# A change to a kernel

A Trainium2 kernel in raw Bass. Each change is traced through the code before it is run; then its result is given, and at the end why.

## The inputs

From the reference program:

~~~python
kernel_name = 'mk_cond_resid_d4_seqx_r2_62f061'
~~~

The reference program's inputs, by name, type and shape:

~~~text
x: float32 [2, 2048, 512]
cond_1024: float32 [2, 512]
L0_cond_Wx: float32 [512, 512]
L0_cond_Wh: float32 [512, 512]
L0_cond_b: float32 [512]
L2_cond_W_ih: float32 [512, 512]
L2_cond_W_hh: float32 [512, 512]
L2_cond_b_ih: float32 [512]
L2_cond_b_hh: float32 [512]
L3_cond_Wz: float32 [1024, 512]
L3_cond_bz: float32 [512]
L3_cond_Wr: float32 [1024, 512]
L3_cond_br: float32 [512]
L3_cond_Wh: float32 [1024, 512]
L3_cond_bh: float32 [512]
L3_cond_Wp: float32 [512, 512]
L3_cond_bp: float32 [512]
~~~

## The kernel

This version passes the check below. Parts that the changes do not touch are left out, as marked.

~~~python
import concourse.bass as bass
from concourse import mybir
from contextlib import ExitStack
B, T, D = 2, 2048, 512
P = 128
QUAD = 32
NJ = P // QUAD
KT = D // P
STEPS = QUAD // B
# ... lines 10 to 16 stand in the diff
GATE_PIECES = ((0, PROP), (PROP, HALF), (HALF, STEPS))
KH = KT // 2
W = P // 2
PARTS = 3
SPLIT_OPS = (2 * PARTS - 1) * KT
def cond_resid_kernel(nc, xT, condT, w_rnn_x, w_rnn_h, b_rnn, w_ih, w_hh, b_ih, b_hh,
                      w_rc_x, w_z_x, w_r_h, w_z_h, w_c_h, b_rcz, w_p, b_p, rnn_spill, gates_spill, out):
# ... lines 24 to 27 left out
    with ctx:
        def sb(name, *free, dtype=fp32):
            return ctx.enter_context(nc.sbuf_tensor(name, [P, *free], dtype))[:]
        def sem(name):
            return ctx.enter_context(nc.semaphore(name))
        def piece_sems(name):
            return [sem(name + "_low"), sem(name + "_high")]
        rnn_x = sb("rnn_x", KT, D)
        rnn_h = sb("rnn_h", KT, NJ, P)
        rnn_h_parts = sb("rnn_h_parts", KT, NJ, PARTS, P, dtype=bf16)
        z_h_parts = sb("z_h_parts", KT, NJ, PARTS, P, dtype=bf16)
        ih = sb("ih", KT, D)
        hh = sb("hh", KT, D)
        rcz_x = sb("rcz_x", KT, NJ, 3 * P)
        r_h = sb("r_h", KT, D)
        z_h = sb("z_h", KT, NJ, P)
        c_h = sb("c_h", KT, D)
# ... lines 45 to 52 stand in the diff
        zeros = sb("zeros", QUAD)
        cond = sb("cond", KT, B)
        ones = sb("ones", QUAD)
        x_next = sb("x_next", KT, ROWS)
        x_mid = sb("x_mid", KT, ROWS)
        rnn_hist = sb("rnn_hist", KT, ROWS)
        rnn_rows = sb("rnn_rows", P)
        gates_rows = sb("gates_rows", 3, P)
        rnn_seeds = sb("rnn_seeds", STEPS, P)
        gates_seeds = sb("gates_seeds", STEPS, 3, P)
        x1 = sb("x1", KT, ROWS)
        qx = sb("qx", KT, ROWS)
        qx_half = sb("qx_half", 2, ROWS)
        qx_sum = sb("qx_sum", ROWS)
        logit = sb("logit", ROWS)
        top = sb("top", STEPS)
        shifted = sb("shifted", ROWS)
        expd = sb("expd", ROWS)
        denom = sb("denom", STEPS)
        inv = sb("inv", STEPS)
        weight = sb("weight", ROWS)
        weight1 = sb("weight1", ROWS)
        x2 = sb("x2", KT, ROWS)
        mid_T = sb("mid_T", KT, ROWS)
# ... lines 77 to 82 stand in the diff
        h_term_T = sb("h_term_T", KT, QUAD)
        l_state, l_pre = sb("l_state", KT, PARTS, B), sb("l_pre", KT, B)
        l_T, z_T = sb("l_T", KT, QUAD), sb("z_T", KT, QUAD)
        r_tanh, z_tanh = sb("r_tanh", KT, B), sb("z_tanh", KT, B)
        z_pre = sb("z_pre", KT, B)
# ... lines 88 to 92 left out
        def part(h, q, k=slice(0, KT)):
            k0, k1 = (k.start, k.stop) if isinstance(k, slice) else (k, k + 1)
            first = B * SCAN * k0 + SCAN - 1 + q
            words = h[:, first:first + B * SCAN * (k1 - k0) - SCAN + 1:SCAN]
            return words.rearrange("p (k b) -> p k b", b=B) if isinstance(k, slice) else words
# ... lines 98 to 109 left out
        ps_z, ps_l, ps_mid, ps_p = (bank(n) for n in ("ps_z", "ps_l", "ps_mid", "ps_p"))
# ... lines 111 to 115 left out
        logits_at, rnn_in_at = slice(0, ROWS), slice(3 * P, 4 * P)
        loaded_rnn, loaded_ih, loaded_gru = sem("loaded_rnn"), sem("loaded_ih"), sem("loaded_gru")
        x_next_loaded, x_mid_loaded, stored = sem("x_next_loaded"), sem("x_mid_loaded"), sem("stored")
        banks_clear, banks_open, ones_set, states_set = sem("banks_clear"), sem("banks_open"), sem("ones_set"), sem("states_set")
        h_term_product, h_term_T_done = sem("h_term_product"), sem("h_term_T_done")
        h_term_a_done, h_term_ready = sem("h_term_a_done"), sem("h_term_ready")
        l_seeded, l_product, l_T_done, l_pre_done, l_tanh_done = (
            sem(n) for n in ("l_seeded", "l_product", "l_T_done", "l_pre_done", "l_tanh_done"))
        l_state_done, l_rest_done, l_ready = sem("l_state_done"), sem("l_rest_done"), sem("l_ready")
        cond_split, rnn_weight_parts = sem("cond_split"), sem("rnn_weight_parts")
        c_weights_halved = sem("c_weights_halved")
        loaded_z, z_weight_parts = sem("loaded_z"), sem("z_weight_parts")
        h_rest_done, h_parts_ready, z_pre_done = sem("h_rest_done"), sem("h_parts_ready"), sem("z_pre_done")
        r_seeded, r_product = sem("r_seeded"), piece_sems("r_product")
        r_T_done, r_tanh_done = piece_sems("r_T_done"), piece_sems("r_tanh_done")
        z_seeded, z_product, z_T_done, z_tanh_done = (sem(n) for n in ("z_seeded", "z_product", "z_T_done", "z_tanh_done"))
        c_seeded, c_product = sem("c_seeded"), piece_sems("c_product")
        c_T_done = piece_sems("c_T_done")
        c_and_kept_done, c_tanh_high_done = sem("c_and_kept_done"), sem("c_tanh_high_done")
        rh_ready = piece_sems("rh_ready")
        state_ready, h_pre_ready = piece_sems("state_ready"), piece_sems("h_pre_ready")
        p_seeded, p_product, p_T_done = sem("p_seeded"), sem("p_product"), sem("p_T_done")
        x1_done, qx_done, qx_half_done, qx_sum_done = (sem(n) for n in ("x1_done", "qx_done", "qx_half_done", "qx_sum_done"))
        logit_product, logit_done, top_done, shifted_done = (sem(n) for n in ("logit_product", "logit_done", "top_done", "shifted_done"))
# ... lines 140 to 148 stand in the diff
        gates_fetched = [sem("gates_fetched_%d" % first) for first, _ in GATE_PIECES]
        y_ready, x3_ready = sem("y_ready"), sem("x3_ready")
        def after(engine, semaphore, count):
            if not isinstance(count, int) or count > 0:
                engine.wait_ge(semaphore, count)
        def running(i):
# ... lines 155 to 160 stand in the diff
            return not isinstance(i, int) or LAG <= i + 1 < CHUNKS + LAG
        def group(i, u):
            return GROUPS * (i - LAG) + u // PROP + 1
        def scanned(i, t, u):
            if u % PROP == PROP - 1:
                return h_pre, h_pre_ready, group(i, u)
            return h_odd if u % 2 else h_even, state_ready, t + AHEAD + 1
        def entering(u):
            return h_even if u % 2 else h_odd
        def rnn_behind(i, u):
            return not isinstance(i, int) or 0 < STEPS * i + u <= STEPS * CHUNKS
        def last_step(i, u):
            return isinstance(i, int) and i == CHUNKS + LAG - 1 and u == STEPS - 1
        def rnn_runs(i, u):
            return not isinstance(i, int) or STEPS * i + u < STEPS * CHUNKS
        def all_iterations(engine, iteration):
# ... lines 177 to 180 left out
            for i in range(CHUNKS - 2, CHUNKS + LAG):
# ... lines 182 to 185 left out
        def _(sp):
            sp.dma_start(x_next[:, :, :], xT[0, :, :, :]).then_inc(x_next_loaded, 16)
            for tile, dram in ((rnn_x, w_rnn_x), (bias_rnn, b_rnn), (cond, condT), (rnn_h.rearrange("p k j n -> p k (j n)"), w_rnn_h)):
                sp.dma_start(tile, dram).then_inc(loaded_rnn, 16)
            sp.dma_start(x_mid[:, :, :], xT[0, :, :, :]).then_inc(x_mid_loaded, 16)
            for tile, dram in ((hh, w_hh), (bias_ih, b_ih), (bias_hh, b_hh), (ih, w_ih)):
                sp.dma_start(tile, dram).then_inc(loaded_ih, 16)
            def spill_rnn(chunk):
                sp.wait_ge(rnn_rows_done, chunk + 1)
                for half in range(2):
                    after(sp, rnn_fetched[half], 16 * B * chunk)
# ... lines 197 to 214 stand in the diff
                                     gates_spill.rearrange("(j t b) g n -> j t b g n", j=NJ, b=B)[:, steps, b, gates, :])\
# ... lines 216 to 222 stand in the diff
            sp.dma_start(z_h.rearrange("p k j n -> p k (j n)"), w_z_h).then_inc(loaded_z, 16)
            for tile, dram in ((rcz_x[:, :, :, 0:2 * P], w_rc_x), (rcz_x[:, :, :, 2 * P:3 * P], w_z_x.rearrange("p k (j n) -> p k j n", j=NJ)), (bias_rcz, b_rcz), (bias_p, b_p), (r_h, w_r_h), (c_h, w_c_h), (prop_w, w_p)):
# ... lines 225 to 253 stand in the diff
            all_iterations(sp, iteration)
            sp.wait_ge(stored, 16 * CHUNKS)
        @block.gpsimd
        def _(pool):
            tt = nc.gpsimd.tensor_tensor
            nc.gpsimd.memset(ones[:, :], 1.0).then_inc(ones_set, 1)
# ... lines 260 to 265 stand in the diff
            tt(h_term_a[:, :, :], h_term_T[:, :, 0:B], bias_hh[:, :].unsqueeze(2).to_broadcast([P, KT, B]), ALU.add).then_inc(h_term_a_done, 1)
            pool.wait_ge(h_term_a_done, 1)
            tt(h_term[:, :, :], h_term_a[:, :, :], bias_ih[:, :].unsqueeze(2).to_broadcast([P, KT, B]), ALU.add).then_inc(h_term_ready, 1)
            pool.wait_ge(h_term_ready, 1)
            for k in range(KT):
                last = tt(h_rep[:, k, :].rearrange("p (t b) -> p t b", b=B), zeros[:, :].rearrange("p (t b) -> p t b", b=B),
                          h_term[:, k, :].unsqueeze(1).to_broadcast([P, STEPS, B]), ALU.add)
            last.then_inc(h_rep_ready, 1)
            def output(i, u):
                t = STEPS * (i - LAG) + u
# ... lines 276 to 278 left out
                tt(y[:, :, rows], x3[:, :, rows], part(h, 0), ALU.add).then_inc(y_ready, 1)
            def split(i, u):
                t = STEPS * i + u
                pool.wait_ge(l_state_done, t + 1)
                tt(l_state[:, :, 1, :], l_state[:, :, 0, :], top_halves(l_state[:, :, 0, :]), ALU.subtract).then_inc(l_rest_done, 1)
# ... lines 284 to 286 left out
                tt(l_state[:, :, 2, :], l_state[:, :, 1, :], top_halves(l_state[:, :, 1, :]), ALU.subtract).then_inc(l_ready, 1)
            def by_step(tile):
                return tile.rearrange("p (t b) -> p t b", b=B)
            def iteration(i):
                rnn, mid, gru, proj = running(i)
                if gru:
                    after(pool, stored, 16 * (i - LAG))
                for u in range(STEPS):
                    if gru and u > 0:
                        output(i, u - 1)
                    if mid and u == 5:
                        pool.wait_ge(expd_done, i)
                        tt(denom[:, :], by_step(expd[:, :])[:, :, 0], by_step(expd[:, :])[:, :, 1], ALU.add).then_inc(denom_done, 1)
                    if rnn_behind(i, u):
                        split(i, u - 1)
                    if mid and u == 0:
                        pool.wait_ge(l_tanh_done, STEPS * i)
                        pool.wait_ge(x_mid_loaded, 16 * i)
                        tt(x1[:, :, :], x_mid[:, :, :], rnn_hist[:, :, :], ALU.add).then_inc(x1_done, 1)
                    if mid and u == 1:
                        pool.wait_ge(x1_done, i)
                        for k in range(KT):
                            last = tt(by_step(qx[:, k, :]), by_step(x1[:, k, :]), cond[:, k, :].unsqueeze(1).to_broadcast([P, STEPS, B]), ALU.mult)
                        last.then_inc(qx_done, 1)
                    if mid and u == 2:
                        pool.wait_ge(qx_done, i)
                        tt(qx_half[:, :, :], qx[:, 0:2, :], qx[:, 2:4, :], ALU.add).then_inc(qx_half_done, 1)
                        pool.wait_ge(qx_half_done, i)
                        tt(qx_sum[:, :], qx_half[:, 0, :], qx_half[:, 1, :], ALU.add).then_inc(qx_sum_done, 1)
                    if mid and u == 4:
                        pool.wait_ge(top_done, i)
                        tt(by_step(shifted[:, :]), by_step(logit[:, :]), top[:, :].unsqueeze(2).to_broadcast([P, STEPS, B]),
                           ALU.subtract).then_inc(shifted_done, 1)
                    if mid and u == 5:
                        pool.wait_ge(inv_done, i)
                        tt(by_step(weight[:, :]), by_step(expd[:, :]), inv[:, :].unsqueeze(2).to_broadcast([P, STEPS, B]),
                           ALU.mult).then_inc(weight_done, 1)
                        pool.wait_ge(weight_done, i)
                        tt(weight1[:, :], weight[:, :], ones[:, :], ALU.add).then_inc(weight1_done, 1)
                        pool.wait_ge(weight1_done, i)
                        tt(x2[:, :, :], x1[:, :, :], weight1[:, :].unsqueeze(1).to_broadcast([P, KT, ROWS]), ALU.mult).then_inc(x2_done, 1)
                    if mid and u == 9:
                        pool.wait_ge(mid_tanh_done, i)
                        tt(x3_new[:, :, :], x2[:, :, :], mid_tanh[:, :, :], ALU.add).then_inc(x3_new_done, 1)
# ... lines 331 to 339 stand in the diff
            def product(psum, rows, stationary, weights, width=P, seeded=False):
                for k in range(KT):
                    for j in range(NJ):
                        last = nc.tensor.matmul(psum[QUAD * j:QUAD * j + rows, 0:width], stationary(k), weights(k, j),
                                                start=(k == 0 and not seeded), stop=(k == KT - 1), skip_group_check=seeded)
                return last
            def seeded_product(psum, stationary, w, tiles):
                for k in tiles:
                    for j in range(NJ):
                        last = nc.tensor.matmul(psum[QUAD * j:QUAD * j + B, 0:P], stationary(k), w[:, k, P * j:P * (j + 1)],
                                                start=False, stop=(k == KT - 1), skip_group_check=True)
                return last
            def product_in_parts(psum, state_parts, w_parts, tiles=range(KT)):
                for k in tiles:
                    for q in range(PARTS):
                        for j in range(NJ):
                            last = nc.tensor.matmul(psum[QUAD * j:QUAD * j + PARTS * B, 0:P], state_parts(k), w_parts[:, k, j, q, :],
                                                    start=False, stop=(k == KT - 1 and q == PARTS - 1), skip_group_check=True)
                return last
            def halved_product(pair, at, stationary, w, ready, count, done, early=((0, 0), (0, 1), (1, 0))):
                def piece(k, n):
                    for j in range(NJ):
                        last = nc.tensor.matmul(pair[QUAD * j:QUAD * j + B, n, at:at + W], stationary(k), w[:, k, P * j + W * n:P * j + W * (n + 1)],
                                                start=False, stop=(k == KT - 1), skip_group_check=True)
                    return last
                pe.wait_ge(ready[0], count)
                for k, n in early:
                    piece(k, n)
                pe.wait_ge(ready[1], count)
                for n in range(2):
                    for k in range(KT):
                        if (k, n) not in early:
                            last = piece(k, n)
                    last.then_inc(done[n], 1)
            def open_bank(psum):
                for j in range(NJ):
                    last = nc.tensor.matmul(psum[QUAD * j:QUAD * (j + 1), 0:P], zeros[:, :], rnn_x[:, 0, 0:P], start=True, stop=True)
# ... lines 377 to 407 stand in the diff
                pe.wait_ge(mid_seeded, i)
                product(ps_mid, ROWS, lambda k: x2[:, k, :], columns(ih), seeded=True).then_inc(mid_product, 1)
# ... lines 410 to 416 stand in the diff
                if gru:
                    h = entering(u)
                    halved_product(ps_r, R_AT, lambda k: part(h, 0, k), r_h, state_ready, t, r_product)
                    pe.wait_ge(h_parts_ready, t)
                    product_in_parts(ps_z, lambda k: state_columns(h, k), z_h_parts).then_inc(z_product, 1)
                    halved_product(ps_c, C_AT, lambda k: rh[:, k, :], c_h, rh_ready, t, c_product)
                if rnn:
                    if not gru:
                        pe.wait_ge(l_seeded, t + 1)
                    after(pe, l_ready, t)
                    state = lambda k: rows_of(top_halves(l_state[:, k, :, :]))
                    product_in_parts(ps_l, state, rnn_h_parts, range(0, 1))
                    if advance is not None:
                        advance()
                    product_in_parts(ps_l, state, rnn_h_parts, range(1, KT)).then_inc(l_product, 1)
                elif advance is not None:
                    advance()
            def propagation(g):
                for n, k in enumerate(PIECES):
                    pe.wait_ge(h_pre_ready[n], g)
                    last = seeded_product(ps_p, lambda k: part(h_pre, 0, k), prop_w, range(k.start, k.stop))
                last.then_inc(p_product, 1)
            for i in range(LAG):
                if i == 1:
                    pe.wait_ge(loaded_gru, 16 * 7)
                for u in range(STEPS):
# ... lines 443 to 464 stand in the diff
                pe.reg_add(even, even, 2)
                pe.reg_add(odd, odd, 2)
            def pair_of_steps(rnn):
                step(rnn, True, even, 0)
                step(rnn, True, odd, 1, two_steps_on)
            def next_group():
# ... lines 471 to 477 stand in the diff
                    return "chunks_" + name + "_" + part
                def arm(part):
                    return nc.body(label(part), valid_engines=[pe.engine])
                pe.addr_align(256, offset=0, max_nops=0)
                pe.br(label("pair"))
                with arm("pair"):
                    pair_of_steps(rnn)
                    pe.br_lt(even, stop, on_true=label("pair"), on_false=label("group"))
                with arm("group"):
                    propagation(groups)
                    pe.br_lt(even, after_mid, on_true=label("early"), on_false=label("late"))
# ... lines 489 to 495 stand in the diff
                    project_mid(chunk)
                    next_group()
                    pe.br(label("pair"))
                with arm("late"):
                    pe.br_lt(even, after_gates, on_true=label("gates"), on_false=label("last"))
                with arm("gates"):
                    project_gates(chunk)
# ... lines 503 to 510 stand in the diff
                nc.switch_bb(label("done"))
            def last_chunk():
                pe.br("tail_pair")
                with nc.body("tail_pair", valid_engines=[pe.engine]):
                    pair_of_steps(False)
                    pe.br_lt(even, stop, on_true="tail_pair", on_false="tail_group")
                with nc.body("tail_group", valid_engines=[pe.engine]):
                    propagation(groups)
                    next_group()
                    pe.br_lt(even, STEPS * (CHUNKS + LAG) - PROP, on_true="tail_pair", on_false="tail_end")
# ... lines 521 to 527 stand in the diff
        @block.vector
        def _(dve):
            tt = nc.vector.tensor_tensor
            for psum in (ps_r[:, 0, :], ps_r[:, 1, :], ps_z, ps_c[:, 0, :], ps_c[:, 1, :], ps_l, ps_mid, ps_p):
                last = nc.vector.memset(psum[:, :], 0.0)
            last.then_inc(banks_clear, 1)
# ... lines 534 to 537 left out
            for n, k in enumerate(((0, KH), (KH, KT))):
                nc.vector.memset(rh[:, k[0]:k[1], :], 0.0).then_inc(rh_ready[n], AHEAD - 1)
            for h in (h_even, h_odd):
                last = nc.vector.memset(part(h, 2), 0.0)
            last.then_inc(h_parts_ready, AHEAD - 1)
# ... lines 543 to 545 left out
            def transpose_piece(n, product, pair, at, pieces, T_done, count):
                dve.wait_ge(product[n], count)
                nc.vector.transpose(pieces[n].rearrange("p k r -> p (k r)"), pair[:, n, at:at + W]).then_inc(T_done[n], 1)
            def flat(tile):
                return tile.rearrange("p k r -> p (k r)")
            def rnn_input_rows(chunk):
                dve.wait_ge(rnn_in_product, chunk + 1)
                after(dve, rnn_spilled, 16 * chunk)
                tt(rnn_rows[:, :], ps_mid[:, rnn_in_at], bias_rnn[:, :], ALU.add).then_inc(rnn_rows_done, 1)
            dve.wait_ge(loaded_rnn, 16 * 4)
            rnn_input_rows(0)
            for n, k in enumerate(PIECES):
                nc.vector.tensor_copy(part(h_odd, 0, k), cond[:, k, :]).then_inc(state_ready[n], AHEAD)
            nc.vector.tensor_copy(l_state[:, :, 0, :], cond[:, :, :]).then_inc(cond_split, 1)
            dve.wait_ge(cond_split, 1)
            tt(l_state[:, :, 1, :], l_state[:, :, 0, :], top_halves(l_state[:, :, 0, :]), ALU.subtract).then_inc(cond_split, 1)
            dve.wait_ge(cond_split, 2)
            tt(l_state[:, :, 2, :], l_state[:, :, 1, :], top_halves(l_state[:, :, 1, :]), ALU.subtract).then_inc(states_set, 1)
            def split_weights(w, w_parts, done, ops):
                for n in ops:
                    stage, k = n // KT, n % KT
                    after(dve, done, n - KT + 1)
                    if stage % 2 == 0:
                        nc.vector.tensor_copy(w_parts[:, k, :, stage // 2, :], w[:, k, :, :]).then_inc(done, 1)
                    else:
                        tt(w[:, k, :, :], w[:, k, :, :], w_parts[:, k, :, stage // 2, :], ALU.subtract).then_inc(done, 1)
# ... lines 572 to 578 stand in the diff
                transposed(flat(l_T[:, :, :]), ps_l).then_inc(l_T_done, 1)
            def summed_parts(tile, rows):
                return nc.vector.tensor_reduce(tile[:, :, :], rows, mybir.AxisListType.X, ALU.add)
            def rnn_pre(i, u):
                dve.wait_ge(l_T_done, STEPS * i + u + 1)
                summed_parts(l_pre, l_T[:, :, 0:PARTS * B].rearrange("p k (q b) -> p k b q", b=B)).then_inc(l_pre_done, 1)
            def split_state(i, u):
                t = STEPS * (i - LAG) + u
                h = entering(u)
                dve.wait_ge(state_ready[1], t + AHEAD)
                after(dve, y_ready, t - 1)
                tt(part(h, 1), part(h, 0), part_top(h, 0), ALU.subtract).then_inc(h_rest_done, 1)
# ... lines 591 to 593 left out
                tt(part(h, 2), part(h, 1), part_top(h, 1), ALU.subtract).then_inc(h_parts_ready, 1)
            def iteration(i):
                rnn, mid, gru, proj = running(i)
                for u in range(STEPS):
                    t = STEPS * (i - LAG) + u
                    if gru:
                        split_state(i, u)
                    if rnn_behind(i, u) and not gru:
                        rnn_T(i, u - 1)
                        rnn_pre(i, u - 1)
                    if gru:
                        transpose_piece(0, r_product, ps_r, R_AT, r_T, r_T_done, t + 1)
                        if rnn_behind(i, u):
                            rnn_pre(i, u - 1)
                        transpose_piece(1, r_product, ps_r, R_AT, r_T, r_T_done, t + 1)
                        for n, k in enumerate(PIECES):
                            dve.wait_ge(r_tanh_done[n], t + 1)
                            nc.vector.scalar_tensor_tensor(rh[:, k, :], r_tanh[:, k, :], 1.0, part(entering(u), 0, k), ALU.add, ALU.mult).then_inc(rh_ready[n], 1)
                        dve.wait_ge(z_product, t + 1)
                        transposed(flat(z_T[:, :, :]), ps_z).then_inc(z_T_done, 1)
# ... lines 614 to 620 stand in the diff
                        dve.wait_ge(mid_product, i)
                        transposed(flat(mid_T[:, :, :]), ps_mid).then_inc(mid_T_done, 1)
                    if mid and u == 4:
                        dve.wait_ge(logit_done, i)
                        pair = logit[:, :].rearrange("p (t b) -> p t b", b=B)
                        tt(top[:, :], pair[:, :, 0], pair[:, :, 1], ALU.max).then_inc(top_done, 1)
                    if mid and u == 5:
                        dve.wait_ge(denom_done, i)
                        nc.vector.reciprocal(inv[:, :], denom[:, :]).then_inc(inv_done, 1)
                    if gru:
                        transpose_piece(0, c_product, ps_c, C_AT, c_T, c_T_done, t + 1)
                        dve.wait_ge(z_tanh_done, t + 1)
                        nc.vector.scalar_tensor_tensor(scan_add[:, :, :, 1], z_tanh[:, :, :], 1.0, part(entering(u), 0), ALU.add, ALU.mult).then_inc(c_and_kept_done, 1)
                        transpose_piece(1, c_product, ps_c, C_AT, c_T, c_T_done, t + 1)
                        h, ready, _ = scanned(i, t, u)
                        for n, k in enumerate(PIECES):
# ... lines 637 to 640 left out
                            nc.vector.tensor_tensor_scan(scan_row(h, k),
                                                         scan_mul[:, k, :, :].rearrange("p k b s -> p (k b s)"),
                                                         scan_add[:, k, :, :].rearrange("p k b s -> p (k b s)"),
                                                         0.0, ALU.mult, ALU.add).then_inc(ready[n], 1)
# ... lines 645 to 656 left out
        def _(act):
            def seed(psum, rows):
                return nc.scalar.activation(psum[:, 0:P], rows, ACT.Copy)
            def seed_pair(pair, at, rows):
                return nc.scalar.activation(pair[:, :, at:at + W], rows.rearrange("p (h n) -> p h n", h=2), ACT.Copy)
            def seed_rnn(i, u):
# ... lines 663 to 665 left out
                seed(ps_l, rnn_seeds[:, u, :]).then_inc(l_seeded, 1)
            def seed_gate(i, u, gate, psum, T_done, seeded):
                for piece, (first, _) in enumerate(GATE_PIECES):
                    if u == first:
                        act.wait_ge(gates_fetched[piece], 16 * 2 * B * (i - LAG + 1))
                after(act, T_done, STEPS * (i - LAG) + u)
                if gate == 2:
                    seed(psum, gates_seeds[:, u, gate, :]).then_inc(seeded, 1)
                else:
                    seed_pair(psum, R_AT if gate == 0 else C_AT, gates_seeds[:, u, gate, :]).then_inc(seeded, 1)
            def seed_next_gate(i, u, gate, psum, T_done, seeded):
                if u < STEPS - 1:
                    seed_gate(i, u + 1, gate, psum, T_done, seeded)
                elif next_gru(i):
                    seed_gate(i + 1, 0, gate, psum, T_done, seeded)
            def rnn_state(i, u):
                act.wait_ge(l_pre_done, STEPS * i + u + 1)
                nc.scalar.activation(l_state[:, :, 0, :], l_pre[:, :, :], ACT.Tanh).then_inc(l_state_done, 1)
            def rnn_tanh(i, u):
# ... lines 685 to 691 stand in the diff
                for u in range(STEPS):
                    t = STEPS * (i - LAG) + u
                    if rnn_behind(i, u) and not gru:
                        rnn_state(i, u - 1)
# ... lines 696 to 702 stand in the diff
                    if mid and u == 4:
                        act.wait_ge(logit_product, i)
                        nc.scalar.activation(logit[:, :], ps_mid[:, logits_at], ACT.Copy, scale=float(D) ** -0.5).then_inc(logit_done, 1)
                    if mid and u == 5:
# ... lines 707 to 715 stand in the diff
                    if mid and u == 10:
                        if isinstance(i, int) and i == 1:
                            act.wait_ge(loaded_gru, 16 * 7)
                        nc.scalar.activation(ps_mid[:, 0:3 * P], bias_rcz[:, :, :].rearrange("p g n -> p (g n)"), ACT.Copy).then_inc(gates_in_seeded, 1)
# ... lines 720 to 726 stand in the diff
                            nc.scalar.activation(r_tanh[:, k, :], r_T[n][:, :, 0:B], ACT.Tanh, scale=0.5).then_inc(r_tanh_done[n], 1)
                            if rnn_behind(i, u):
                                if n == 0:
                                    rnn_state(i, u - 1)
                                else:
                                    rnn_tanh(i, u - 1)
                        if rnn:
                            seed_rnn(i, u)
                    if gru:
# ... lines 736 to 738 left out
                        nc.scalar.activation(z_tanh[:, :, :], z_pre[:, :, :], ACT.Tanh, scale=-0.5).then_inc(z_tanh_done, 1)
                        act.wait_ge(z_tanh_done, t + 1)
                        nc.scalar.activation(scan_mul[:, :, :, 1], z_tanh[:, :, :], ACT.Copy, bias=1.0, scale=-1.0)
# ... lines 742 to 749 left out
                    if u % PROP == PROP - 1:
                        if gru and not last_step(i, u):
# ... lines 752 to 755 left out
                            seed(ps_p, bias_p[:, :]).then_inc(p_seeded, 1)
                            seed_next_gate(i, u, 1, ps_c, c_T_done[1], c_seeded)
                if isinstance(i, int) and i == LAG - 1:
                    act.wait_ge(loaded_gru, 16 * 7)
                    seed(ps_p, bias_p[:, :]).then_inc(p_seeded, 1)
# ... lines 761 to 774 left out
        return np.ascontiguousarray(np.repeat(b.reshape(NJ, P), QUAD, axis=0))
# ... lines 776 to 792 left out
    args.append(nc.dram_tensor("gates_spill", (P, 3, P), mybir.dt.float32, kind="Internal").ap())
# ... lines 794 to 798 left out
~~~

## The check

Each version is built for the chip and then run in the instruction-level simulator with its race detector on. The run must end, and the outputs must be finite and agree with the reference within bounds. A version can fail by a data race, a semaphore race, a deadlock, NaN or inf, wrong values, a read of memory that it has not written, or a refusal by the build. The simulator fills memory that was never written with NaN and refuses most reads of bytes that still belong to an earlier tile.

## Change 1, to the kernel above

~~~diff
--- before.py
+++ after.py
@@ -10,7 +10,7 @@
 ROWS = STEPS * B
 CHUNKS = T // STEPS
 PROP = 4
-LAG = 2
+LAG = 3
 GROUPS = STEPS // PROP
 HALF = STEPS // 2
 AHEAD = STEPS * LAG
@@ -45,8 +45,9 @@
         prop_w = sb("prop_w", KT, D)
         bias_ih = sb("bias_ih", KT)
         bias_hh = sb("bias_hh", KT)
-        mid_seeds = sb("mid_seeds", 2, P)
-        h_rows, bias_rnn = mid_seeds[:, 0, :], mid_seeds[:, 1, :]
+        chunk_seeds = sb("chunk_seeds", 2, P)
+        zero_rows, bias_rnn = chunk_seeds[:, 0, :], chunk_seeds[:, 1, :]
+        h_rows = sb("h_rows", P)
         h_rep = sb("h_rep", KT, ROWS)
         bias_rcz = sb("bias_rcz", 3, P)
         bias_p = sb("bias_p", P)
@@ -77,6 +78,7 @@
         mid_tanh = sb("mid_tanh", KT, ROWS)
         x3_new = sb("x3_new", KT, ROWS)
         x3 = sb("x3", KT, ROWS)
+        x3_held = sb("x3_held", KT, ROWS)
         y = sb("y", KT, ROWS)
         h_term = sb("h_term", KT, B)
         h_term_a = sb("h_term_a", KT, B)
@@ -140,9 +142,10 @@
         expd_done, denom_done, inv_done, weight_done = (sem(n) for n in ("expd_done", "denom_done", "inv_done", "weight_done"))
         weight1_done, x2_done, mid_product, mid_T_done = (sem(n) for n in ("weight1_done", "x2_done", "mid_product", "mid_T_done"))
         mid_tanh_done, x3_new_done, gates_in_product = (sem(n) for n in ("mid_tanh_done", "x3_new_done", "gates_in_product"))
-        gates_rows_done = sem("gates_rows_done")
+        rc_rows_done, z_rows_done = sem("rc_rows_done"), sem("z_rows_done")
         rnn_in_product, rnn_rows_done = sem("rnn_in_product"), sem("rnn_rows_done")
         mid_seeded, gates_in_seeded = sem("mid_seeded"), sem("gates_in_seeded")
+        chunk_seeded, z_in_product, x3_held_ready = sem("chunk_seeded"), sem("z_in_product"), sem("x3_held_ready")
         h_rep_ready, h_rows_done = sem("h_rep_ready"), sem("h_rows_done")
         rnn_spilled, gates_spilled, seeds_clear = sem("rnn_spilled"), sem("gates_spilled"), sem("seeds_clear")
         rnn_fetched = [sem("rnn_fetched_0"), sem("rnn_fetched_1")]
@@ -155,6 +158,8 @@
             if not isinstance(i, int):
                 return True, True, True, True
             return i < CHUNKS, 1 <= i <= CHUNKS, LAG <= i, i + 2 < CHUNKS
+        def gates_behind(i):
+            return not isinstance(i, int) or 2 <= i <= CHUNKS + 1
         def next_rnn(i):
             return not isinstance(i, int) or i + 1 < CHUNKS
         def next_gru(i):
@@ -197,18 +202,17 @@
                 sp.dma_start(rnn_spill, rnn_rows[:, :]).then_inc(rnn_spilled, 16)
             def fetch_rnn(chunk, half):
                 steps = slice(HALF * half, HALF * (half + 1))
-                sp.wait_ge(rnn_spilled, 16 * (chunk + 1))
+                if half == 0:
+                    sp.wait_ge(rnn_spilled, 16 * (chunk + 1))
                 after(sp, l_seeded, STEPS * chunk - STEPS + HALF * (half + 1))
                 for b in range(B):
                     sp.dma_start(rnn_seeds[b:P:QUAD, steps, :], rnn_spill.rearrange("(j t b) n -> j t b n", j=NJ, b=B)[:, steps, b, :])\
                       .then_inc(rnn_fetched[half], 16)
-            def fetch_gates(chunk, piece, gru_step=None):
+            def fetch_gates(chunk, piece, beside=None):
                 first, last = GATE_PIECES[piece]
                 steps = slice(first, last)
-                if piece == 0:
-                    sp.wait_ge(gates_spilled, 16 * (chunk + 1))
-                if gru_step is not None:
-                    sp.wait_ge(rh_ready[0], gru_step + AHEAD)
+                if beside is not None:
+                    sp.wait_ge(r_product[1], beside + 1)
                 for b in range(B):
                     for gates, row in ((slice(0, 2), b), (slice(2, 3), PARTS * b)):
                         sp.dma_start(gates_seeds[row:P:QUAD, steps, gates, :],
@@ -216,7 +220,7 @@
                           .then_inc(gates_fetched[piece], 16)
             sp.wait_ge(rnn_in_product, 1)
             sp.dma_start(x_next[:, :, :], xT[1, :, :, :]).then_inc(x_next_loaded, 16)
-            sp.wait_ge(seeds_clear, 3)
+            sp.wait_ge(seeds_clear, 4)
             spill_rnn(0)
             fetch_rnn(0, 0)
             fetch_rnn(0, 1)
@@ -225,29 +229,31 @@
                 sp.dma_start(tile, dram).then_inc(loaded_gru, 16)
             def iteration(i):
                 rnn, mid, gru, proj = running(i)
+                t = STEPS * (i - LAG)
+                if gru:
+                    fetch_gates(i - LAG, 2, t + PROP - 1)
+                if rnn and not (isinstance(i, int) and i == 0):
+                    fetch_rnn(i, 1)
                 if proj:
                     sp.wait_ge(rnn_in_product, i + 2)
                     sp.dma_start(x_next[:, :, :], xT[i + 2, :, :, :]).then_inc(x_next_loaded, 16)
+                if next_rnn(i):
+                    spill_rnn(i + 1)
+                if gates_behind(i):
+                    sp.wait_ge(rc_rows_done, i - 1)
+                    sp.wait_ge(z_rows_done, i - 1)
+                    for piece in range(3):
+                        after(sp, gates_fetched[piece], 16 * 2 * B * (i - 2))
+                    sp.dma_start(gates_spill, gates_rows[:, :, :]).then_inc(gates_spilled, 16)
+                    sp.wait_ge(gates_spilled, 16 * (i - 1))
                 if mid and (not isinstance(i, int) or i < CHUNKS):
                     sp.wait_ge(x1_done, i)
                     sp.dma_start(x_mid[:, :, :], xT[i, :, :, :]).then_inc(x_mid_loaded, 16)
-                if next_rnn(i):
-                    spill_rnn(i + 1)
-                if gru:
-                    fetch_gates(i - LAG, 2, STEPS * (i - LAG) + PROP - 1)
+                if gates_behind(i):
+                    fetch_gates(i - 2, 0, t + 2 * PROP - 1 if gru else None)
+                    fetch_gates(i - 2, 1, t + 3 * PROP - 1 if gru else None)
                 if next_rnn(i):
                     fetch_rnn(i + 1, 0)
-                if mid:
-                    if gru:
-                        sp.wait_ge(rh_ready[0], STEPS * i + PROP)
-                    for piece in range(3):
-                        after(sp, gates_fetched[piece], 16 * 2 * B * (i - 1))
-                    sp.wait_ge(gates_rows_done, i)
-                    sp.dma_start(gates_spill, gates_rows[:, :, :]).then_inc(gates_spilled, 16)
-                    fetch_gates(i - 1, 0)
-                    fetch_gates(i - 1, 1, STEPS * (i - LAG) + STEPS - 1 if gru else None)
-                if next_rnn(i):
-                    fetch_rnn(i + 1, 1)
                 if gru:
                     sp.wait_ge(y_ready, STEPS * (i - LAG + 1))
                     sp.dma_start(out[i - LAG, :, :, :], y[:, :, :]).then_inc(stored, 16)
@@ -260,6 +266,7 @@
             nc.gpsimd.memset(rnn_seeds[:, :, :], 0.0).then_inc(seeds_clear, 1)
             nc.gpsimd.memset(gates_seeds[:, :, :, :], 0.0).then_inc(seeds_clear, 1)
             nc.gpsimd.memset(zeros[:, :], 0.0).then_inc(seeds_clear, 1)
+            nc.gpsimd.memset(zero_rows, 0.0).then_inc(seeds_clear, 1)
             pool.wait_ge(loaded_rnn, 16 * 4)
             pool.wait_ge(loaded_ih, 16 * 4)
             pool.wait_ge(h_term_T_done, 1)
@@ -331,9 +338,13 @@
                 if gru:
                     output(i, STEPS - 1)
                     pool.wait_ge(y_ready, STEPS * (i - LAG + 1))
+                if gates_behind(i):
+                    pool.wait_ge(x3_held_ready, i - 1)
+                    tt(x3[:, :, :], x3_held[:, :, :], zeros[:, :].unsqueeze(1).to_broadcast([P, KT, ROWS]), ALU.add).then_inc(x3_ready, 1)
+                    pool.wait_ge(x3_ready, i - 1)
                 if mid:
-                    tt(x3[:, :, :], x2[:, :, :], mid_tanh[:, :, :], ALU.add).then_inc(x3_ready, 1)
-                    pool.wait_ge(x3_ready, i)
+                    tt(x3_held[:, :, :], x2[:, :, :], mid_tanh[:, :, :], ALU.add).then_inc(x3_held_ready, 1)
+                    pool.wait_ge(x3_held_ready, i)
             all_iterations(pool, iteration)
         @block.tensor
         def _(pe):
@@ -377,31 +388,32 @@
                 return last
             def columns(w):
                 return lambda k, j: w[:, k, P * j:P * (j + 1)]
-            def project_rnn_input(chunk, x_due=None):
+            def project_rnn_input(chunk, x_due=None, seeds_due=None):
                 pe.wait_ge(x_next_loaded, 16 * (chunk + 1) if x_due is None else x_due)
-                seeded = chunk is None or chunk > LAG
-                if not seeded:
-                    after(pe, rnn_rows_done, chunk)
+                seeded = not (isinstance(chunk, int) and chunk == 0)
+                if seeded:
+                    pe.wait_ge(chunk_seeded, chunk if seeds_due is None else seeds_due)
                 product(ps_mid[:, rnn_in_at], ROWS, lambda k: x_next[:, k, :], columns(rnn_x), seeded=seeded).then_inc(rnn_in_product, 1)
             pe.wait_ge(banks_clear, 1)
             pe.wait_ge(loaded_rnn, 16 * 4)
             project_rnn_input(0)
-            pe.wait_ge(seeds_clear, 3)
+            pe.wait_ge(seeds_clear, 4)
             for psum in (ps_l, ps_z, ps_p, ps_r[:, 0, :], ps_r[:, 1, :], ps_c[:, 0, :], ps_c[:, 1, :]):
                 open_bank(psum).then_inc(banks_open, 1)
-            project_rnn_input(1)
             pe.wait_ge(loaded_ih, 16 * 4)
+            pe.wait_ge(rnn_rows_done, 1)
             product(ps_mid, B, lambda k: cond[:, k, :], columns(hh)).then_inc(h_term_product, 1)
+            pe.wait_ge(h_term_T_done, 1)
+            for at in range(0, 4 * P, P):
+                open_bank(ps_mid[:, at:at + P]).then_inc(banks_open, 1)
             pe.wait_ge(states_set, 1)
             pe.wait_ge(ones_set, 1)
             pe.wait_ge(rnn_weight_parts, SPLIT_OPS)
-            def softmax_logits(i):
+            def softmax_logits(i, seeds_due=None):
                 pe.wait_ge(qx_sum_done, i)
+                pe.wait_ge(chunk_seeded, i + 1 if seeds_due is None else seeds_due)
                 for j in range(NJ):
-                    nc.tensor.matmul(ps_mid[QUAD * j:QUAD * (j + 1), logits_at], ones[:, :], qx_sum[:, :], start=True, stop=True)
-                for j in range(NJ):
-                    last = nc.tensor.matmul(ps_mid[QUAD * j:QUAD * (j + 1), :], zeros.bitcast(bf16)[:, 0:QUAD], rnn_h_parts[:, 0, :, 0, :],
-                                            start=False, stop=True, skip_group_check=True)
+                    last = nc.tensor.matmul(ps_mid[QUAD * j:QUAD * (j + 1), logits_at], ones[:, :], qx_sum[:, :], start=False, stop=True, skip_group_check=True)
                 last.then_inc(logit_product, 1)
             def project_mid(i):
                 pe.wait_ge(x2_done, i)
@@ -410,7 +422,9 @@
             def project_gates(i):
                 pe.wait_ge(x3_new_done, i)
                 pe.wait_ge(gates_in_seeded, i)
-                product(ps_mid, ROWS, lambda k: x3_new[:, k, :], lambda k, j: rcz_x[:, k, j, :], 3 * P, seeded=True).then_inc(gates_in_product, 1)
+                product(ps_mid, ROWS, lambda k: x3_new[:, k, :], lambda k, j: rcz_x[:, k, j, 0:2 * P], 2 * P, seeded=True).then_inc(gates_in_product, 1)
+            def project_z():
+                product(ps_mid[:, 2 * P:3 * P], ROWS, lambda k: x3_new[:, k, :], lambda k, j: rcz_x[:, k, j, 2 * P:3 * P], seeded=True).then_inc(z_in_product, 1)
             def rows_of(words):
                 return words.rearrange("p q b -> p (q b)")
             def step(rnn, gru, t, u, advance=None):
@@ -443,22 +457,24 @@
                     step(True, False, STEPS * i + u, u)
                     if i > 0 and u == 3:
                         softmax_logits(i)
+                    if u == 3:
+                        project_rnn_input(i + 1)
                     if i > 0 and u == 7:
                         project_mid(i)
                     if i > 0 and u == 11:
                         project_gates(i)
-                    if u == 15:
-                        project_rnn_input(i + 2)
+                    if i > 0 and u == 15:
+                        project_z()
             pe.wait_ge(r_seeded, 1)
             pe.wait_ge(c_seeded, 1)
             pe.wait_ge(p_seeded, 1)
             pe.wait_ge(z_seeded, 1)
             pe.wait_ge(c_weights_halved, 1)
             pe.wait_ge(z_weight_parts, SPLIT_OPS)
-            names = ("even", "odd", "stop", "groups", "chunk", "after_logits", "after_mid", "after_gates", "x_due")
-            even, odd, stop, groups, chunk, after_logits, after_mid, after_gates, x_due = (pe.alloc_register(n) for n in names)
+            names = ("even", "odd", "stop", "groups", "chunk", "after_logits", "after_mid", "after_gates", "x_due", "seeds_due")
+            even, odd, stop, groups, chunk, after_logits, after_mid, after_gates, x_due, seeds_due = (pe.alloc_register(n) for n in names)
             turns = {even: AHEAD, odd: AHEAD + 1, stop: AHEAD + PROP, groups: 1, chunk: LAG, after_logits: AHEAD + PROP + 1,
-                     after_mid: AHEAD + 2 * PROP + 1, after_gates: AHEAD + 3 * PROP + 1, x_due: 16 * (LAG + 3)}
+                     after_mid: AHEAD + 2 * PROP + 1, after_gates: AHEAD + 3 * PROP + 1, x_due: 16 * (LAG + 2), seeds_due: LAG + 1}
             for register, value in turns.items():
                 pe.reg_mov(register, value)
             def two_steps_on():
@@ -471,7 +487,7 @@
                 pe.reg_add(stop, stop, PROP)
                 pe.reg_add(groups, groups, 1)
             def next_chunk():
-                for register, gain in ((chunk, 1), (after_logits, STEPS), (after_mid, STEPS), (after_gates, STEPS), (x_due, 16)):
+                for register, gain in ((chunk, 1), (after_logits, STEPS), (after_mid, STEPS), (after_gates, STEPS), (x_due, 16), (seeds_due, 1)):
                     pe.reg_add(register, register, gain)
             def chunks(name, last, rnn, rnn_in):
                 def label(part):
@@ -489,7 +505,9 @@
                 with arm("early"):
                     pe.br_lt(even, after_logits, on_true=label("logits"), on_false=label("mid"))
                 with arm("logits"):
-                    softmax_logits(chunk)
+                    softmax_logits(chunk, seeds_due)
+                    if rnn_in:
+                        project_rnn_input(None, x_due, seeds_due)
                     next_group()
                     pe.br(label("pair"))
                 with arm("mid"):
@@ -503,8 +521,7 @@
                     next_group()
                     pe.br(label("pair"))
                 with arm("last"):
-                    if rnn_in:
-                        project_rnn_input(None, x_due)
+                    project_z()
                     next_group()
                     next_chunk()
                     pe.br_lt(chunk, last, on_true=label("pair"), on_false=label("done"))
@@ -521,7 +538,7 @@
                 nc.switch_bb("tail_end")
                 for n in range(2):
                     pair_of_steps(False)
-            chunks("full", CHUNKS - 2, True, True)
+            chunks("full", CHUNKS - 1, True, True)
             chunks("fed", CHUNKS, True, False)
             chunks("drain", CHUNKS + 1, False, False)
             last_chunk()
@@ -572,7 +589,6 @@
             split_weights(rnn_h, rnn_h_parts, rnn_weight_parts, range(SPLIT_OPS))
             dve.wait_ge(h_term_product, 1)
             transposed(flat(h_term_T[:, :, :]), ps_mid).then_inc(h_term_T_done, 1)
-            rnn_input_rows(1)
             dve.wait_ge(states_set, 1)
             def rnn_T(i, u):
                 dve.wait_ge(l_product, STEPS * i + u + 1)
@@ -614,7 +630,6 @@
                         dve.wait_ge(z_T_done, t + 1)
                         summed_parts(z_pre, z_T[:, :, 0:PARTS * B].rearrange("p k (b q) -> p k b q", b=B)).then_inc(z_pre_done, 1)
                     if u == 0 and isinstance(i, int) and i == 1:
-                        rnn_input_rows(2)
                         dve.wait_ge(h_rep_ready, 1)
                         transposed(h_rows, flat(h_rep[:, :, :])).then_inc(h_rows_done, 1)
                     if mid and u == 8:
@@ -685,7 +700,7 @@
                 if u == 0 and not (isinstance(i, int) and i == 0):
                     act.wait_ge(x1_done, i)
                 nc.scalar.activation(rnn_hist[:, :, B * (u % STEPS):B * (u % STEPS + 1)], l_pre[:, :, :], ACT.Tanh).then_inc(l_tanh_done, 1)
-            act.wait_ge(banks_open, 7)
+            act.wait_ge(banks_open, 11)
             act.wait_ge(states_set, 1)
             def iteration(i):
                 rnn, mid, gru, proj = running(i)
@@ -696,7 +711,14 @@
                         rnn_tanh(i, u - 1)
                     if rnn and not gru:
                         seed_rnn(i, u)
-                    if mid and u == 0 and next_rnn(i) and not (isinstance(i, int) and i == 1):
+                    if gates_behind(i) and u == 0:
+                        act.wait_ge(z_in_product, i - 1)
+                        after(act, gates_spilled, 16 * (i - 2))
+                        nc.scalar.activation(gates_rows[:, 2, :], ps_mid[:, 2 * P:3 * P], ACT.Copy).then_inc(z_rows_done, 1)
+                    if u == 1 and (mid or next_rnn(i)):
+                        act.wait_ge(rnn_rows_done, min(i + 1, CHUNKS) if isinstance(i, int) else i + 1)
+                        nc.scalar.activation(ps_mid.rearrange("p (g n) -> p g n", g=4)[:, 0:4:3, :], chunk_seeds[:, :, :], ACT.Copy).then_inc(chunk_seeded, 1)
+                    if u == 4 and next_rnn(i):
                         act.wait_ge(rnn_in_product, i + 2)
                         after(act, rnn_spilled, 16 * (i + 1))
                         nc.scalar.activation(rnn_rows[:, :], ps_mid[:, rnn_in_at], ACT.Copy).then_inc(rnn_rows_done, 1)
@@ -707,9 +729,7 @@
                         act.wait_ge(logit_done, i)
                         if isinstance(i, int) and i == 1:
                             act.wait_ge(h_rows_done, 1)
-                        if next_rnn(i):
-                            act.wait_ge(rnn_rows_done, i + 2)
-                        nc.scalar.activation(ps_mid.rearrange("p (g n) -> p g n", g=4)[:, 0:4:3, :], mid_seeds[:, :, :], ACT.Copy).then_inc(mid_seeded, 1)
+                        seed(ps_mid, h_rows[:, :]).then_inc(mid_seeded, 1)
                     if mid and u == 9:
                         act.wait_ge(mid_T_done, i)
                         nc.scalar.activation(mid_tanh[:, :, :], mid_T[:, :, :], ACT.Tanh).then_inc(mid_tanh_done, 1)
@@ -720,7 +740,7 @@
                     if mid and u == 12:
                         act.wait_ge(gates_in_product, i)
                         after(act, gates_spilled, 16 * (i - 1))
-                        nc.scalar.activation(gates_rows[:, :, :].rearrange("p g n -> p (g n)"), ps_mid[:, 0:3 * P], ACT.Copy).then_inc(gates_rows_done, 1)
+                        nc.scalar.activation(gates_rows[:, 0:2, :].rearrange("p g n -> p (g n)"), ps_mid[:, 0:2 * P], ACT.Copy).then_inc(rc_rows_done, 1)
                     if gru:
                         for n, k in enumerate(PIECES):
                             act.wait_ge(r_T_done[n], t + 1)
~~~

### Trace

1. Hunks in order.
- `LAG` 2→3, so `AHEAD` goes 32→48.
- `mid_seeds` becomes `chunk_seeds` (`zero_rows`, `bias_rnn`). `h_rows` becomes its own tile and `x3_held` is new.
- Semaphores: `rc_rows_done` and `z_rows_done` replace `gates_rows_done`. `chunk_seeded`, `z_in_product` and `x3_held_ready` are new.
- `gates_behind(i)` holds for 2..CHUNKS+1.
- SP: waits in the fetches and the order of the iteration change; `seeds_clear` goes 3→4.
- Pool: memset of `zero_rows`; x3 now goes through `x3_held`.
- PE prologue: `project_rnn_input(1)` is removed, and four `open_bank` calls on `ps_mid` are added.
- PE loop: logits use `start=False` and the full-width zero matmul is gone. `project_gates` is narrowed, `project_z` added, and the RNN projection moves to the logits arm. Registers and bounds change.
- DVE: `rnn_input_rows(1)` and `(2)` are removed.
- ACT: `banks_open` 11, the z copy at u=0, chunk seeds at u=1, RNN rows at u=4, the mid seed from `h_rows`, rc rows at u=12.

2. Space: `h_rows` adds 512 B and `x3_held` 4·32·4 = 512 B per partition. Growth is small.

3. Does the prologue order hold? PE projects chunk 0, DVE adds the bias and raises `rnn_rows_done` to 1, and PE waits for 1 before the `hh` product. DVE transposes `ps_mid`, and PE waits for `h_term_T_done` before opening the bank. Openings number 7+4 = 11, matching `act.wait_ge(banks_open, 11)`. `zero_rows` is written before `seeds_clear` reaches 4, which PE awaits before opening, so ACT's first read of it is ordered.

4. Chunk seeds. At i=0, u=1, ACT waits `rnn_rows_done` ≥ 1 and makes `chunk_seeded` 1. PE at u=3 waits 1 and projects chunk 1, and `rnn_in_product` becomes 2. ACT at u=4 waits 2 and copies the rows. At i=1 the seed waits 2, and `softmax_logits(1)` waits i+1 = 2. At i=CHUNKS the wait is `min(CHUNKS+1, CHUNKS)`; there are 1+(CHUNKS-1) increments, so it is met.

5. PE registers at i=3: `even` 48, `stop` 52, `after_logits` 53, `after_mid` 57, `after_gates` 61. Groups end at 52 (logits), 56 (mid), 60 (gates), 64 (last). `x_due` = 16·5 = 80 for chunk 4, which is five loads; `seeds_due` = 4 = i+1. "full" runs to chunk CHUNKS-2, whose projection feeds CHUNKS-1. "drain" covers CHUNKS, and the tail covers CHUNKS+1 and CHUNKS+2. The counts agree.

6. Can SP block for ever? At i=2 there is no gru: it spills gates chunk 0 after `rc_rows_done` and `z_rows_done` reach 1, then fetches pieces 0 and 1. At i=3 piece 2 waits `r_product[1]` ≥ 4, and its rows are needed only at step 8. The next spill waits 64 on each piece, and each has four DMAs of 16. Half 1 of the RNN fetch waits `l_seeded` ≥ 16i, met at the end of the previous iteration. Half 1 has no spill wait of its own, but half 0 on the same SP stream waited for that spill. In later trips pieces 0 and 1 wait for `r_product[1]` to reach t+8 and t+12, past the steps whose rows they replace. No cycle appears.

7. Does `project_z` write the bank while ACT reads rc rows? The two touch one PSUM bank, where the Trainium skill says different columns still collide. ACT's read stands at u=12 before its seeds and tanhs for later steps, which PE needs before it reaches u=15. The ACT z copy at u=0 waits `z_in_product`, and PE's next touch of the bank waits for `chunk_seeded`, raised later on ACT's FIFO queue. Ordered.

8. Gate rows and x3. The z copy waits `gates_spilled` 16(i-2) and rc 16(i-1), so both follow the preceding spill. Pool writes x3 after `y_ready` and waits `x3_ready` before replacing `x3_held`. At i=2 it copies chunk 0, and gru at i=3 uses that. The added zero has shape [P, KT, 32], which matches. The waits inside `output` are partly left out.

9. Which written bits does `ps_mid` hold after the four openings? The added lines are `for at in range(0, 4 * P, P): open_bank(ps_mid[:, at:at + P])`, each matmul with `start=True`. The skill's PSUM page says such a matmul clears the bits of the whole 2 KiB bank in the quadrants it writes, then sets those of its own columns. `ps_mid` is 512 fp32 columns, one bank. The opening at 0 sets 0:128. The opening at 128 clears those and sets 128:256. The opening at 256 leaves only 256:384, and the one at 384 leaves only 384:512. The data is zero everywhere, but bits remain set only on the last quarter.

10. Do later matmuls repair this before a seed matters? Chunk 1's RNN projection uses 384:512, whose bits are set, so its bias survives. At i=1 the logits write columns 0:32 with `start=False`; the bits are clear, so they overwrite a zero seed harmlessly and set 0:32. The removed lines had written all 512 columns with zeros after the logits' start, which set every bit. Nothing replaces them now.

11. `project_mid(1)` follows. ACT has seeded columns 0:128 with `h_rows`, and engine writes do not set bits. The k=0 matmul adds on 0:32 but overwrites on 32:128, dropping the `h_rows` seed for 96 of 128 columns in every quadrant. That seed carries cond times `w_hh` plus both biases. `project_gates(1)` then overwrites the r/c seed at 128:256, and `project_z` the seed at 256:384. From i=2 all bits are set, since no later matmul into `ps_mid` uses `start=True`, so the damage is to the first chunk's x3 and gates, and the recurrent state carries it on.

12. Weighing: waits, counts and bank accesses close, so no hang or race is found. The bit loss occurs on every schedule and gives finite numbers. The missing cond term goes through tanh into x3 of the first 16 steps, too large to expect within bounds. The remaining doubt is whether the simulator clears the full bank on each start; the former full-width zero matmul after the logits' `start=True` fits that it does. Wrong values are forecast.

Verdict before the run: it gives wrong values (chance of passing: 23 in 100).

### Result

The version passed the check.

## Why change 1 passed

A near version failed with a data race:

~~~text
PsumBankConflict: PSUM bank conflict (core 0): Activation READ(ps_mid) and the earlier PE WRITE(ps_mid) both use PSUM bank 2, partitions 0-31, and nothing orders them: the earlier instruction is PE instruction #1069 and engine Activation is only synchronized with PE instructions through #1056.
Prior Instruction I-2613 :  PE Matmult out=[dt.float32@ps_mid_set+384:[[512, 32], [1, 128]]] in=[dt.float32@rnn_x_set+1536:[[2048, 128], [1, 128]], dt.float32@x_next_set+96:[[128, 128], [1, 32]]] start_tensor_calc=False stop_tensor_calc=True tile_size=(128, 32) tile_position=(0, 0) 
[cut]
~~~

From that version to this one (the hunks that bear on the fault; 4 others are left out):

~~~diff
--- before.py
+++ after.py
@@ -717,13 +717,13 @@
                         nc.scalar.activation(gates_rows[:, 2, :], ps_mid[:, 2 * P:3 * P], ACT.Copy).then_inc(z_rows_done, 1)
                     if u == 1 and (mid or next_rnn(i)):
-                        after(act, rnn_rows_done, i + 1)
+                        act.wait_ge(rnn_rows_done, min(i + 1, CHUNKS) if isinstance(i, int) else i + 1)
                         nc.scalar.activation(ps_mid.rearrange("p (g n) -> p g n", g=4)[:, 0:4:3, :], chunk_seeds[:, :, :], ACT.Copy).then_inc(chunk_seeded, 1)
-                    if mid and u == 4:
-                        act.wait_ge(logit_product, i)
-                        nc.scalar.activation(logit[:, :], ps_mid[:, logits_at], ACT.Copy, scale=float(D) ** -0.5).then_inc(logit_done, 1)
                     if u == 4 and next_rnn(i):
                         act.wait_ge(rnn_in_product, i + 2)
                         after(act, rnn_spilled, 16 * (i + 1))
                         nc.scalar.activation(rnn_rows[:, :], ps_mid[:, rnn_in_at], ACT.Copy).then_inc(rnn_rows_done, 1)
+                    if mid and u == 4:
+                        act.wait_ge(logit_product, i)
+                        nc.scalar.activation(logit[:, :], ps_mid[:, logits_at], ACT.Copy, scale=float(D) ** -0.5).then_inc(logit_done, 1)
                     if mid and u == 5:
                         act.wait_ge(logit_done, i)
~~~

The easiest break is in `ps_mid` around u=3 and u=4. PE now issues `softmax_logits` and then `project_rnn_input` into columns 384:512 of the same bank, while Activation reads the logits from it. A wait on `logit_product` alone covers only the logit matmuls.

The near version read the logits first. Its message pairs an Activation read with PE #1069, ordered only through #1056. The printed operands (`rnn_x_set+1536`, `x_next_set+96`) are tile k=3, j=0 of the projection, its 13th matmul, and 1056 + 13 = 1069. The read is the logit copy: of Activation's printed reads of `ps_mid`, only that one waits for the logits alone.

Here the rows copy comes first: `act.wait_ge(rnn_in_product, i + 2)`. The logit copy follows on Activation's queue, so the whole projection is already complete. PE's next writes to `ps_mid` wait for `mid_seeded`, raised later on that queue. In the last trips `next_rnn(i)` is false, but no projection is issued there either. The same-bank rule is in the message and in the Trainium skill.

The forecast fault did not show. By the skill, the four `start=True` openings leave only columns 384:512 marked, so the first chunk's seeds in columns 32:384 would be overwritten. The passing run disagrees with that account or hides its effect. No message shows which. The chip was not run, and this pass does not clear it there.

The trace in hindsight. The forecast was wrong. Step 9 applied the skill's whole-bank clear to `open_bank(ps_mid[:, at:at + P]).then_inc(banks_open, 1)`, and step 12 assumed that the check models it. Its support, the removed full-width zero matmul, does not settle it: the old kernel never called `open_bank` on `ps_mid`, so in the first chunk that matmul was also needed if a start marks only its own columns. Four openings tiling 0:512 leave the whole bank marked only under that narrower reading. The bit count itself follows from the skill. Steps 10 and 11 hold for the chip only by that rule, not run, and the size of the error in step 12 was not computed.

Step 7 tested only `project_z` against the rc and z reads. No step set `logit[:, :], ps_mid[:, logits_at]` beside the moved `project_rnn_input`. Step 4 quoted the waits there without asking about that bank. So step 12's claim that bank accesses close was unsupported, though true.

To carry over. When a matmul group is moved next to another in one PSUM bank and its quadrants, check that every reader there either waits for the later group too or comes first, with that group waiting for it, even for different columns. Before forecasting failure from the bank-wide clear of a start, compute the size of the error.
